# A change to a kernel

A Trainium2 kernel in Tile. Each change is traced through the code before it is run; then its result is given, and at the end why.

## The inputs

From the reference program:

~~~python
kernel_name = 'mk_gnn_resnorm_d1_gnn_r8_220b8f'
_drawn_inputs = setup_inputs
def setup_inputs(seed: int=0):
    np.random.seed(seed)
    _w = jnp.asarray
    def _rec_inputs():
        import jax
        import jax.numpy as jnp
        _gk = jax.random.key(seed)
        x = -0.0005121 + 1.001 * jax.random.normal(jax.random.fold_in(_gk, 1), (6250, 64), jnp.float32)
        _s = jax.random.randint(jax.random.fold_in(_gk, 2), (100000,), 0, 6250, jnp.int32)
        _d = jax.random.randint(jax.random.fold_in(_gk, 3), (100000,), 0, 6250, jnp.int32)
        _loop = jnp.arange(6250, dtype=jnp.int32)
        src = jnp.concatenate([_s, _d, _loop])
        dst = jnp.concatenate([_d, _s, _loop])
        _o = jnp.argsort(dst, stable=True)
        src = src[_o]
        dst = dst[_o]
        edge_attr_64 = -8.16379e-05 + 0.999858 * jax.random.normal(jax.random.fold_in(_gk, 11), (206250, 64), jnp.float32)
        return (x, src, dst, edge_attr_64)
    x, src, dst, edge_attr_64 = _rec_inputs()
    def _L0_gnn_setup():
        import jax, jax.numpy as jnp
        import numpy as np
        N = 6250
        EG = 200000
        IN = 64
        OUT = 64
        H = 4
        D = OUT // H
        key = jax.random.key(seed)
        ks = jax.random.split(key, 12)
        s = 1.0 / np.sqrt(IN)
        return {'x': jax.random.normal(ks[0], (N, IN), jnp.float32), 'edge_attr': jax.random.normal(ks[1], (EG, IN), jnp.float32), 'edge_index': jax.random.randint(ks[2], (2, EG), 0, N, jnp.int32), 'Wq': jax.random.uniform(ks[3], (OUT, IN), jnp.float32, -s, s), 'bq': jax.random.uniform(ks[4], (OUT,), jnp.float32, -s, s), 'Wk': jax.random.uniform(ks[5], (OUT, IN), jnp.float32, -s, s), 'bk': jax.random.uniform(ks[6], (OUT,), jnp.float32, -s, s), 'We': jax.random.uniform(ks[7], (OUT, IN), jnp.float32, -s, s), 'be': jax.random.uniform(ks[8], (OUT,), jnp.float32, -s, s), 'Wv': jax.random.uniform(ks[9], (OUT, IN), jnp.float32, -s, s), 'bv': jax.random.uniform(ks[10], (OUT,), jnp.float32, -s, s)}
    _L0_gnn_all = _L0_gnn_setup()
    _L0_gnn_in = {k: v for k, v in _L0_gnn_all.items() if k in ('Wq', 'bq', 'Wk', 'bk', 'We', 'be', 'Wv', 'bv')}
    del _L0_gnn_all
    return {'x': x, 'src': src, 'dst': dst, 'edge_attr_64': edge_attr_64, 'L0_gnn_Wq': _L0_gnn_in['Wq'], 'L0_gnn_bq': _L0_gnn_in['bq'], 'L0_gnn_Wk': _L0_gnn_in['Wk'], 'L0_gnn_bk': _L0_gnn_in['bk'], 'L0_gnn_We': _L0_gnn_in['We'], 'L0_gnn_be': _L0_gnn_in['be'], 'L0_gnn_Wv': _L0_gnn_in['Wv'], 'L0_gnn_bv': _L0_gnn_in['bv']}
def setup_inputs(seed=0):
    import zlib
    import numpy as np
    out = dict(_drawn_inputs(seed))
    spreads = {}
    factors = {'L0_gnn_bq': 2.919}
    for name, (base, spread) in spreads.items():
        noise = np.random.default_rng([zlib.crc32(name.encode()), seed]).standard_normal(out[name].shape)
        drawn = base * np.exp(spread * noise) if base else spread * noise
        out[name] = jnp.asarray(drawn.astype(out[name].dtype))
    for name, factor in factors.items():
        out[name] = (out[name] * factor).astype(out[name].dtype)
    return out
~~~

## The kernel

This version passes the check below. Parts that the changes do not touch are left out, as marked.

~~~python
from contextlib import ExitStack
import concourse.bass as bass
import concourse.tile as tile
from concourse import mybir
from concourse._compat import with_exitstack
F32 = mybir.dt.float32
BF16 = mybir.dt.bfloat16
I32 = mybir.dt.int32
AF = mybir.ActivationFunctionType
OP = mybir.AluOpType
AX = mybir.AxisListType
P = 128
N = 6250
C = 64
H = 4
D = C // H
E = 206250
T = -(-E // P)
G = 8
NG = -(-T // G)
STEPS = [(g, 2) for g in range(0, NG - 8, 2)] + [(g, 1) for g in range(NG - 8, NG)]
NS = len(STEPS)
NR2 = 112
ONES = NS - 8
LG = 2
RG = 16
NB = 50
NR = P * NB
RING = 8
STEP = 31
SLACK = 27
BATCHES = 16, 32, 47
KEYS = 26 * 8
W = 42
CB = 10
KVB = 5
XG = 4
TB = 4
PAD = N
SPARE = N + 1
TABLES = 4
BIG = N // P
REST = N - BIG * P
def tiles_of(g):
    return min(G, T - g * G)
def tiles_in(s):
    return sum(tiles_of(g) for g in groups_of(s))
def groups_of(s):
    return range(STEPS[s][0], STEPS[s][0] + STEPS[s][1])
AHEAD = 3
BATCH = 4
FIRST = 2 * AHEAD + 1
LAST = (NG - FIRST + 1) // 4
CUTS = 0, 4, 7, 10, 13, 16, 19, 22, 25
MOST = 4
PIECES = (0, 1), (2, 3), (4, 5), (6, 7)
def place_of(g):
    s = max(s for s in range(NS) if STEPS[s][0] <= g)
    return s, (g - STEPS[s][0]) * G
def is_picked(g, j):
    return g % 2 == 1 and FIRST <= g < FIRST + 4 * LAST and j >= tiles_of(g) - 2
def about_where(g):
    return STEP * g + g // 32
def layer_norm(nc, pool, acc, p, b):
    mean = pool.tile([P, b], F32, name="mean")[:p]
    nc.vector.tensor_reduce(mean, acc, axis=AX.X, op=OP.add)
    nc.vector.tensor_scalar(mean, mean, 1.0 / C, None, op0=OP.mult)
    nc.vector.tensor_sub(acc, acc, mean[:, :, None].to_broadcast([p, b, C]))
    sq = pool.tile([P, b, C], F32, name="sq")[:p]
    nc.scalar.activation(sq, acc, AF.Square)
    var = pool.tile([P, b], F32, name="var")[:p]
    nc.vector.tensor_reduce(var, sq, axis=AX.X, op=OP.add)
# ... lines 73 to 77 left out
def tile_gnn(ctx: ExitStack, tc: tile.TileContext, x, xT, wT, bias, beT, weT, eT, src, src_rows, dst,
             dst_rows, out):
    nc = tc.nc
    consts = ctx.enter_context(tc.tile_pool(name="consts", bufs=1))
    dram = ctx.enter_context(tc.tile_pool(name="dram", bufs=1, space=bass.MemoryType.DRAM))
    ctx.enter_context(tc.manual_schedule())
    kv_tab = dram.tile([NR, 2 * C], F32, name="kv_tab")
    q3_tab = dram.tile([NR, 3 * C], BF16, name="q3_tab")
    key_tab = dram.tile([NR2, 2 * G * P], BF16, name="key_tab")
    kv_v = kv_tab.rearrange("(p b) c -> p b c", p=P)
    q3_v = q3_tab.rearrange("(p b) (i c) -> p b i c", p=P, i=3)
    src_i = consts.tile([P, T], I32, name="src_i")
    dst_i = consts.tile([P, T], I32, name="dst_i")
    kvs = [consts.tile([P, 2 * G, 2 * C], F32, name=f"kv{i}") for i in range(KVB)]
    def kv_of(g):
        s = max(s for s in range(NS) if STEPS[s][0] <= g)
        j = (g - STEPS[s][0]) * G
        return kvs[s % KVB][:, j:j + G, :]
    diff = consts.tile([P, P], I32, name="diff")
    nc.gpsimd.iota(diff, pattern=[[1, P]], base=0, channel_multiplier=-1)
    row_i = consts.tile([P, 1], I32, name="row_i")
    nc.gpsimd.iota(row_i, pattern=[[0, 1]], base=0, channel_multiplier=1)
    ident = consts.tile([P, P], F32, name="ident")
    ident_b = consts.tile([P, P], BF16, name="ident_b")
    row = consts.tile([P, 1], F32, name="row")
    row3 = consts.tile([P, 1], F32, name="row3")
    from_row = consts.tile([P, 1], F32, name="from_row")
    upper = consts.tile([P, 1], F32, name="upper")
    half_b = consts.tile([P, 1], BF16, name="half_b")
    row_b = consts.tile([P, 1], BF16, name="row_b")
    minus_row3 = consts.tile([P, 1], F32, name="minus_row3")
    one_p = consts.tile([P, 1], F32, name="one_p")
    ones_b = consts.tile([3, P], BF16, name="ones_b")
    key = consts.tile([P, T, 2], BF16, name="key")
    key_i = consts.tile([P, KEYS], I32, name="key_i")
    base = consts.tile([2, NR2], I32, name="base")
    above = consts.tile([P, 7, 32], F32, name="above")
    below = consts.tile([P, 7, 32], F32, name="below")
    n_wide = consts.tile([1, 1], I32, name="n_wide")
    we_sb = consts.tile([P, 2 * C], F32, name="we_sb")
    be_p = consts.tile([3, G, C], BF16, name="be_p")
    wkv = consts.tile([P, 2, 2 * C], F32, name="wkv")
    w2 = consts.tile([P, 2 * C], F32, name="w2")
    bkv_p = consts.tile([3, 2, 2 * C], BF16, name="bkv_p")
    parts = consts.tile([P, NB // 2, 3, 2, C], BF16, name="parts")
    be_col = consts.tile([P, 1], F32, name="be_col")
    acc = consts.tile([P, RING, C], F32, name="acc")
    loads = ctx.enter_context(tc.tile_pool(name="loads", bufs=4))
    windows = ctx.enter_context(tc.tile_pool(name="windows", bufs=8))
    B = BIG + 1
    y = consts.tile([P, B, C], F32, name="y")
# ... lines 129 to 133 left out
    ET, QW, at = {}, {}, {}
    SRC, FROM, ODD, KB, TO = ({} for _ in range(5))
    def fetch_edges(q):
        lo, hi = q * LG * G // 2, min((q + 1) * LG * G, T) // 2
        et = loads.tile([P, LG * G // 2, P], F32, name="et")
        nc.sync.dma_start(et[:, :hi - lo, :], eT[:, lo:hi, :])
        for g in range(q * LG, min((q + 1) * LG, NG)):
            ET[g] = et[:, (g % LG) * G // 2:(g % LG + 1) * G // 2, :]
    def fetch_queries(g):
        if g % RG == 0:
            for i in range(2):
                _, vs = nc.values_load_multi_w_load_instructions(
                    base[i:i + 1, g // 2:(g + RG) // 2], engines=[mybir.EngineType.SP], min_val=0,
                    max_val=N, skip_runtime_bounds_check_because="the least of some destinations")
                for k, v in enumerate(vs):
                    at[g + 2 * k + i] = v
        QW[g] = windows.tile([3 * W, C], BF16, name="qw")
        nc.sync.dma_start(QW[g], q3_tab[bass.ds(at[g], W), :].rearrange("n (i c) -> (n i) c", i=3))
    def fetch_sources(m, pool):
        if m < LAST:
            SRC[m] = pool.tile([P, BATCH * P], I32, name="srcs")
            nc.sync.dma_start(SRC[m], src_rows[m:m + 1, :].to_broadcast([P, BATCH * P]))
    def sources(m, from_, odd):
        if m < LAST:
            FROM[m], ODD[m] = from_, odd
            nc.scalar.activation(FROM[m], SRC[m], AF.Identity, bias=from_row, scale=0.5)
            nc.vector.tensor_scalar(ODD[m], SRC.pop(m), 1, None, op0=OP.bitwise_and)
    def fetch_keys(g, pool):
        n = tiles_of(g) * P
        KB[g] = pool.tile([3 * W, G * P], BF16, name="kb", bufs=4)
        nc.sync.dma_start(KB[g][:, :n], key_tab[g // 2:g // 2 + 1, g % 2 * G * P:][:, :n]
                          .to_broadcast([3 * W, n]))
    def onehot_rows(g, to):
        n = tiles_of(g)
        TO[g] = to
        nc.scalar.activation(TO[g][:, :n, :],
                             KB.pop(g)[:, :n * P].rearrange("p (j e) -> p j e", j=n),
                             AF.Square, bias=minus_row3[:3 * W])
    def onehot_rows_rest(g):
        n = tiles_of(g)
        nc.scalar.activation(TO[g][:, :n, :], TO[g][:, :n, :], AF.Relu, bias=one_p[:3 * W],
                             scale=-1.0)
    def keys(t0):
        n = min(KEYS, T - t0)
        nc.vector.tensor_scalar(key_i[:, :n], dst_i[:, t0:t0 + n], P - 1, None, op0=OP.bitwise_and)
        nc.vector.tensor_copy(key[:, t0:t0 + n], key_i[:, :n, None].to_broadcast([P, n, 2]))
    with tc.tile_pool(name="nodes", bufs=1) as nodes, \
            tc.tile_pool(name="chunks", bufs=2) as chunks, \
            tc.tile_pool(name="npsum", bufs=4, space=bass.MemoryType.PSUM) as npsum:
        nc.vector.memset(acc, 0.0)
        about_i = nodes.tile([NG // 2, 2], I32, name="about_i")
        nc.gpsimd.iota(about_i, pattern=[[STEP, 2]], base=0, channel_multiplier=2 * STEP)
        from_i = nodes.tile([P, 7, 32], I32, name="from_i")
        nc.gpsimd.iota(from_i, pattern=[[32 * STEP + 1, 7], [STEP, 32]], base=P - SLACK,
                       channel_multiplier=0)
        over_i = nodes.tile([P, 6], I32, name="over_i")
        nc.gpsimd.iota(over_i, pattern=[[-16, 6]], base=-16, channel_multiplier=1)
        three_i = nodes.tile([P, W], I32, name="three_i")
        nc.gpsimd.iota(three_i, pattern=[[-3, W]], base=-3, channel_multiplier=1)
        src_x = nodes.tile([P, XG * G], I32, name="src_x")
        nc.scalar.dma_start(src_x, src[:, :XG * G])
        w_sb = nodes.tile([C + 1, 3 * C], F32, name="w_sb")
# ... lines 196 to 198 left out
        tab = tables.enter_context(tc.tile_pool(name="tables", bufs=1))
        xT_sb = tab.tile([C + 1, NR], F32, name="xT_sb")
        rows_i = tab.tile([NR2, 2, G * P], I32, name="rows_i")
        key_rows = tab.tile([NR2, 2, G * P], BF16, name="key_rows")
# ... lines 203 to 211 left out
        bkv_all = nodes.tile([P, 2 * C], F32, name="bkv_all")
        nc.sync.dma_start(bkv_all, bias[:, :2 * C].to_broadcast([P, 2 * C]))
        bkv_sb = nodes.tile([3, 2 * C], F32, name="bkv_sb")
        nc.sync.dma_start(bkv_sb, bias[:, :2 * C].to_broadcast([3, 2 * C]))
        be_sb = nodes.tile([3, C], F32, name="be_sb")
# ... lines 217 to 223 left out
        XS = [x_rows[:, g * G:(g + 1) * G, :] for g in range(XG)]
# ... lines 225 to 232 left out
        about = nodes.tile([NG // 2, 2], F32, name="about")
        nc.vector.tensor_copy(about, about_i)
        over = nodes.tile([P, 6], F32, name="over")
        nc.vector.tensor_scalar(over, over_i, -0.5, None, op0=OP.is_gt)
        more32 = nodes.tile([P, 1], F32, name="more32")
        nc.vector.tensor_reduce(more32, over, axis=AX.X, op=OP.add)
        nc.vector.tensor_scalar(about, about, more32[:NG // 2], None, op0=OP.add)
        three = nodes.tile([P, W], F32, name="three")
        nc.vector.tensor_scalar(three, three_i, -0.5, None, op0=OP.is_gt)
        nc.vector.tensor_reduce(row3, three, axis=AX.X, op=OP.add)
# ... lines 243 to 251 left out
        def three_parts(out_, values, n, times):
            part = nodes.tile([3, n], BF16, name="part", bufs=2)
            mask = nodes.tile([3, 1], F32, name="mask", bufs=2)
            cut = nodes.tile([3, n], F32, name="cut", bufs=2)
            nc.vector.memset(cut, 0.0)
            for i in range(3):
                nc.vector.tensor_copy(part, values)
                nc.vector.tensor_scalar(mask, row[:3], float(i), None, op0=OP.is_equal)
                nc.vector.scalar_tensor_tensor(cut, part, mask, cut, op0=OP.mult, op1=OP.add)
                if i < 2:
                    nc.vector.tensor_sub(values, values, part)
            nc.vector.tensor_copy(out_, cut[:, None, :].to_broadcast([3, times, n]))
        def weights():
            nc.vector.tensor_scalar(wkv[:, :, :C], wkv[:, :, :C], 1.0 / D ** 0.5, None, op0=OP.mult)
            nc.vector.tensor_scalar(bkv_all[:, :C], bkv_all[:, :C], 1.0 / D ** 0.5, None, op0=OP.mult)
            nc.vector.tensor_add(w2, wkv[:, 0], wkv[:, 1])
            nc.vector.tensor_scalar(bkv_sb[:, :C], bkv_sb[:, :C], 1.0 / D ** 0.5, None, op0=OP.mult)
        most = nodes.tile([NR2, 2], F32, name="most")
        least = nodes.tile([NR2, 2], F32, name="least")
        def destinations():
            turned = npsum.tile([2, NR2], F32, name="ps")
# ... lines 273 to 276 left out
            off = nodes.tile([NG // 2, 2], F32, name="off")
            nc.vector.tensor_sub(about, least[:NG // 2], about)
            nc.vector.tensor_scalar(off, about, SLACK + 0.5, None, op0=OP.is_gt)
            nc.vector.tensor_add(most[:NG // 2], most[:NG // 2], off)
            nc.vector.tensor_scalar(off, about, -SLACK - 0.5, None, op0=OP.is_lt)
            nc.vector.tensor_add(most[:NG // 2], most[:NG // 2], off)
            wide = nodes.tile([NR2, 1], F32, name="wide")
            nc.vector.tensor_reduce(wide, most, axis=AX.X, op=OP.add)
            one = nodes.tile([NR2, 1], F32, name="one")
            nc.vector.memset(one, 1.0)
# ... lines 287 to 289 left out
            nc.sync.dma_start(key_tab, key_rows.rearrange("p i e -> p (i e)"))
            return wide, one
        def masks():
            nc.vector.tensor_scalar(from_i, from_i, P - 1, None, op0=OP.bitwise_and)
            from_f = nodes.tile([P, 7, 32], F32, name="from_f")
            nc.vector.tensor_copy(from_f, from_i)
            nc.vector.tensor_scalar(above, from_f, row, None, op0=OP.is_le)
            nc.vector.tensor_scalar(below, from_f, row, None, op0=OP.is_gt)
        q3 = nodes.tile([P, NB, 3, C], BF16, name="q3")
        late = []
        def rest_of_q():
            q, two = late.pop(0)
            nc.scalar.activation(q3[:, two, 1], q, AF.Copy)
            nc.vector.tensor_sub(q3[:, two, 2], q, q3[:, two, 1])
        for i in range(NB // CB):
            bs = slice(i * CB, (i + 1) * CB)
            kv_sb = chunks.tile([P, CB, 2 * C], F32, name="kv_sb")
            for b in range(0, CB, 2):
                two = slice(i * CB + b, i * CB + b + 2)
                ps = npsum.tile([P, 2, 3 * C], F32, name="ps")
                for u in range(2):
                    c0 = (i * CB + b + u) * P
                    nc.tensor.matmul(ps[:, u, :], xT_sb[:, c0:c0 + P], w_sb, start=True, stop=True)
                nc.scalar.activation(kv_sb[:, b:b + 2, :], ps[:, :, :2 * C], AF.Copy)
                q = ps[:, :, 2 * C:]
                nc.scalar.activation(q3[:, two, 0], q, AF.Copy)
                nc.vector.tensor_sub(q, q, q3[:, two, 0])
                late.append((q, two))
                if len(late) > 1:
                    rest_of_q()
                if i == 3 and b == 0:
                    nc.vector.tensor_reduce(most, rows_i, axis=AX.X, op=OP.max)
                if i == 3 and b == 6:
                    nc.vector.tensor_reduce(least, rows_i, axis=AX.X, op=OP.min)
            nc.sync.dma_start(kv_v[:, bs, :], kv_sb)
            if i == 0:
# ... lines 326 to 331 left out
        pw = npsum.tile([1, 1], F32, name="ps")
        nc.tensor.matmul(pw, wide, one, start=True, stop=True)
        nc.vector.tensor_copy(n_wide, pw)
        tables.close()
        later = ExitStack()
        late_pool = later.enter_context(tc.tile_pool(name="later", bufs=1))
        x_nodes = late_pool.tile([P, NB, C], F32, name="x_nodes")
# ... lines 339 to 351 left out
        def x_turned(g, h):
            tp = npsum.tile([P, 2, P], F32, name="tp", bufs=2)
            for u in range(2):
                j = 4 * h + 2 * u
                nc.tensor.transpose(tp[:, u, :], XS[g][:, j:j + 2, :].rearrange("p j c -> p (j c)"),
                                    ident)
            xe = nodes.tile([P, 2, P], F32, name="xe", bufs=2)
            nc.scalar.activation(xe, tp, AF.Copy)
            return xe
        def first_kv(g, h, xe):
            pv = npsum.tile([P, 4, 2 * C], F32, name="pv", bufs=2)
            for u in range(2):
                nc.tensor.matmul(pv[:, 2 * u:2 * u + 2, :], xe[:, u, :], wkv, start=True, stop=True)
            nc.vector.tensor_add(kv_of(g)[:, 4 * h:4 * h + 4, :], pv,
                                 bkv_all[:, None, :].to_broadcast([P, 4, 2 * C]))
        def parts_of_x(i, part):
            us = slice(i * 5, (i + 1) * 5)
            xu = x_nodes.rearrange("p (u t) c -> p u t c", t=2)[:, us]
            if part == 2:
                nc.vector.tensor_sub(parts[:, us, 2], xu, parts[:, us, 1])
            else:
                nc.scalar.activation(parts[:, us, part], xu, AF.Copy)
                if part == 0:
                    nc.vector.tensor_sub(xu, xu, parts[:, us, 0])
        order = [(g, h) for g in range(XG) for h in range(2)]
        xe = x_turned(*order[0])
        for i, gh in enumerate(order):
            following = x_turned(*order[i + 1]) if i + 1 < len(order) else None
            first_kv(*gh, xe)
            xe = following
# ... lines 382 to 397 left out
    def edge_values(pe, et, n):
        nc.tensor.matmul(pe[:, :n, :], ones_b, be_p[:, :n, :], start=True, stop=False,
                         skip_group_check=True)
        for u in range(n // 2):
            nc.tensor.matmul(pe[:, 2 * u:2 * u + 2, :], et[:, u, :], we_sb, start=False,
                             stop=u == n // 2 - 1, skip_group_check=True)
    def gather_kv(g, j):
        t = g * G + j
        nc.gpsimd.indirect_dma_start(
            out=kv_of(g)[:, j, :], out_offset=None, in_=kv_tab[:, :],
            in_offset=bass.IndirectOffsetOnAxis(ap=src_i[:, t:t + 1], axis=0))
    for g in range(XG, 2 * KVB):
        for j in range(G):
            if not is_picked(g, j):
                gather_kv(g, j)
    rv = nc.values_load(n_wide[0:1, 0:1], min_val=0, max_val=NR2 * 4)
    with tc.If(rv == 0) as branch:
        with tc.tile_pool(name="work", bufs=2) as work, \
                tc.tile_pool(name="accp", bufs=1) as accp, \
                tc.tile_pool(name="fixed", bufs=1, space=bass.MemoryType.PSUM) as fixed, \
                tc.tile_pool(name="psum", bufs=1, space=bass.MemoryType.PSUM) as psum:
            OH, OF, EB, TERM, MSG, SCORE, HOT = ({} for _ in range(7))
            still = fixed.tile([P, 4 * P], F32, name="still")
            col = still[:, :C].bitcast(BF16)
            block2 = still[:, C:C + NB].bitcast(BF16).rearrange("p (b c) -> p b c", c=2)
            nc.tensor.transpose(col, row_b[:, 0:1].to_broadcast([P, P]), ident_b)
            nc.tensor.transpose(still[:, C:C + NB].bitcast(BF16), half_b[:2 * NB].to_broadcast([2 * NB, P]),
                                ident_b[:2 * NB, :2 * NB])
            room = fixed.tile([P, 4 * P], F32, name="room")
            pa = room[:, :C]
            rooms = room[:, 4 * C:].rearrange("p (j c) -> p j c", j=2)
            px = [fixed.tile([P, 4 * P], F32, name=f"pick{k}") for k in range(2)]
            xs = [accp.tile([P, 4 * P], F32, name=f"x{k}") for k in range(2)]
            ee = fixed.tile([P, G // 2, P], F32, name="ee")
            qq = fixed.tile([P, G // 2, P], F32, name="qq")
            qe = [fixed.tile([P, G, C], F32, name=f"qe{k}") for k in range(2)]
            def pairs(ap):
                return ap.rearrange("p (a b) -> p a b", b=2)
            def from_odd():
                return (work.tile([P, BATCH * P], BF16, name="from"),
                        work.tile([P, BATCH * P], I32, name="odd"))
            def pieces(g):
                return [(g // 4, c) for c in PIECES[g % 4]] if 0 <= g < 4 * LAST else []
            def hots(m, c):
                lo, hi = CUTS[c], CUTS[c + 1]
                HOT[m, c] = work.tile([P, MOST, BATCH * P], BF16, name="hot", bufs=4)
                shape = [P, hi - lo, BATCH * P // 2, 2]
                nc.vector.tensor_tensor(
                    HOT[m, c][:, :hi - lo].rearrange("p b (a c) -> p b a c", c=2),
                    pairs(FROM[m])[:, None].to_broadcast(shape),
                    block2[:, lo:hi, None, :].to_broadcast(shape), op=OP.is_equal)
            def picks(todo):
                for mc in todo:
                    m, c = mc
                    for u in range(CUTS[c], CUTS[c + 1]):
                        for k in range(3):
                            nc.tensor.matmul(px[m % 2], parts[:, u, k].rearrange("p t c -> p (t c)"),
                                             HOT[mc][:, u - CUTS[c], :], start=u == 0 and k == 0,
                                             stop=u == NB // 2 - 1 and k == 2)
                for mc in todo:
                    HOT.pop(mc)
            def picked(m):
                nc.vector.scalar_tensor_tensor(xs[m % 2], ODD.pop(m), upper, px[m % 2], op0=OP.is_equal,
                                               op1=OP.mult)
            def picked_kv(m, i):
                nc.tensor.matmul(rooms, ones_b, bkv_p, start=True, stop=False, skip_group_check=True)
                for j in range(2):
                    nc.tensor.matmul(rooms[:, j], xs[m % 2][:, (2 * i + j) * P:(2 * i + j + 1) * P], w2,
                                     start=False, stop=j == 1, skip_group_check=True)
            def place_kv(m, i):
                g = FIRST + 4 * m + 2 * i
                n = tiles_of(g)
                nc.scalar.activation(kv_of(g)[:, n - 2:n, :], rooms, AF.Copy)
            def lots(s):
                some = []
                for g in groups_of(s):
                    js = [j for j in range(tiles_of(g)) if not is_picked(g, j)]
                    some += [(g, js[:len(js) // 2]), (g, js[len(js) // 2:])]
                return some
            def release(lot, bank):
                g, js = lot
                seen = kv_of(g)[:, js[0]:js[-1] + 1, C:C + 1].bitcast(BF16)[:, :, 1:]
                nc.tensor.matmul(bank[:1, :len(js)], ident_b[:, :1], seen.rearrange("p j c -> p (j c)"),
                                 start=True, stop=True, skip_group_check=True)
            def gather(lot):
                g, js = lot
                for j in js:
                    gather_kv(g, j)
            def edges(g):
                n = tiles_of(g) // 2
                nc.tensor.matmul(ee[:, :n, :], we_sb, ET[g][:, :n, :], start=True, stop=True)
            def biased(g):
                n = tiles_of(g) // 2
                EB[g] = work.tile([P, G // 2, P], F32, name="eb")
                nc.scalar.activation(EB[g][:, :n], ee[:, :n], AF.Identity, bias=be_col)
            def queries(g):
                n = tiles_of(g)
                for u in range(2):
                    nc.tensor.matmul(qq[u * C:(u + 1) * C, :n // 2, :], QW[g], TO[g][:, u:n:2, :],
                                     start=True, stop=True)
            def terms(g):
                n = tiles_of(g) // 2
                TERM[g] = work.tile([P, G // 2, P], F32, name="term")
                nc.vector.tensor_mul(TERM[g][:, :n], EB.pop(g)[:, :n], qq[:, :n])
            def turn(g):
                for u in range(tiles_of(g) // 2):
                    nc.tensor.transpose(qe[g % 2][:, 2 * u:2 * u + 2, :].rearrange("p j c -> p (j c)"),
                                        TERM[g][:, u, :], ident)
            def onehot_edges(s):
                n, t0 = tiles_in(s), STEPS[s][0] * G
                OH[s] = work.tile([P, 2 * G, P], BF16, name="of")
                shape = [P, n, P // 2, 2]
                nc.vector.tensor_tensor(OH[s].rearrange("p t (a c) -> p t a c", c=2)[:, :n],
                                        pairs(col)[:, None].to_broadcast(shape),
                                        key[:, t0:t0 + n, None, :].to_broadcast(shape),
                                        op=OP.is_equal)
            def products(g):
                n = tiles_of(g)
                prod = work.tile([P, G, C], F32, name="prod", bufs=1)
                nc.vector.tensor_mul(prod[:, :n, :], kv_of(g)[:, :n, :C], qe[g % 2][:, :n, :])
                SCORE[g] = work.tile([P, G, H], F32, name="score", bufs=3)
                score = SCORE[g][:, :n]
                nc.vector.tensor_reduce(score, prod[:, :n, :].rearrange("p g (h d) -> p g h d", h=H),
                                        axis=AX.X, op=OP.add)
                nc.vector.tensor_scalar(score, score, -5.0, 5.0, op0=OP.max, op1=OP.min)
            def weigh(g):
                score = SCORE[g][:, :tiles_of(g)]
                nc.scalar.activation(score, score, AF.Exp)
            def message(g):
                s, k = place_of(g)
                if k == 0:
                    MSG[s] = work.tile([P, 2 * G, C], F32, name="msg")
                n = tiles_of(g)
                nc.vector.tensor_mul(MSG[s][:, k:k + n, :].rearrange("p g (h d) -> p g h d", h=H),
                                     kv_of(g)[:, :n, C:].rearrange("p g (h d) -> p g h d", h=H),
                                     SCORE[g][:, :n, :, None].to_broadcast([P, n, H, D]))
            def widen(s):
                n = tiles_in(s)
                if s <= ONES:
                    OF[s] = work.tile([P, 2 * G, P], F32, name="off", bufs=1)
                else:
                    OF[s] = OF[ONES][:, (s - ONES) % 2 * G:][:, :G]
                nc.scalar.activation(OF[s][:, :n, :], OH.pop(s)[:, :n, :], AF.Copy)
            def pa_of(s):
                return {NS - 3: px[0][:, :C], NS - 2: px[1][:, :C]}.get(s, pa)
            def sums(s, between=None):
                n = tiles_in(s)
                for j in range(n):
                    if j == n // 2 and between is not None:
                        release(*between)
                    nc.tensor.matmul(pa_of(s), OF[s][:, j, :], MSG[s][:, j, :], start=j == 0, stop=j == n - 1,
                                     skip_group_check=True)
            def mask_of(mask, s):
                g = STEPS[s][0]
                return mask[:, g // 32, g % 32:g % 32 + 1]
            def first_row(s):
                return about_where(STEPS[s][0]) - SLACK
            def add(s):
                b = first_row(s) // P
                for k, mask in ((b, above), (b + 1, below)):
                    if 0 <= k < BIG + 1:
                        slot = acc[:, k % RING]
                        nc.vector.scalar_tensor_tensor(slot, pa_of(s), mask_of(mask, s), slot,
                                                       op0=OP.mult, op1=OP.add)
            stats = accp.tile([P, B, 2], F32, name="stats")
            rstd = accp.tile([P, B], F32, name="rstd")
            due = {b: min([s for s in range(NS) if first_row(s) >= (b + 1) * P] + [NS])
                   for b in range(B)}
            assert due[B - 3] <= NS - 4 and due[B - 2] < NS and first_row(NS - 1) // P == B - 1
            assert BATCHES[-1] == B - 2
            def close(b):
                slot = acc[:, b % RING]
                nc.vector.tensor_copy(y[:, b, :], slot)
                if b + RING < B:
                    n = P if b + RING < BIG else REST
                    nc.sync.dma_start(slot[:n], x[(b + RING) * P:(b + RING) * P + n, :])
            def spreads(b):
                six = work.tile([P, 6], F32, name="six")
                nc.vector.bn_stats(six, y[:, b, :])
                nc.vector.bn_aggr(stats[:, b, :], six)
            def roots(lo, hi):
                nc.vector.tensor_scalar(rstd[:, lo:hi], stats[:, lo:hi, 1], 1e-5, None, op0=OP.add)
                nc.scalar.activation(rstd[:, lo:hi], rstd[:, lo:hi], AF.Sqrt)
            def scales(lo, hi):
                nc.vector.reciprocal(rstd[:, lo:hi], rstd[:, lo:hi])
            def norm(b):
                nc.vector.tensor_scalar(y[:, b, :], y[:, b, :], stats[:, b, 0:1], rstd[:, b:b + 1],
                                        op0=OP.subtract, op1=OP.mult)
                n = P if b < BIG else REST
                nc.sync.dma_start(out[b * P:b * P + n, :], y[:n, b, :])
            def last_add(s):
                nc.vector.scalar_tensor_tensor(y[:, B - 1, :], pa, mask_of(above, s), y[:, B - 1, :],
                                               op0=OP.mult, op1=OP.add)
            closed, scaled, normed = 0, 0, 0
            step_of = {g: s for s in range(NS) for g in groups_of(s)}
            ends = {groups_of(s)[-1]: s for s in range(NS)}
            fetch_sources(1, work)
            for g in range(4, 6):
                fetch_keys(g, work)
            fetch_edges(2)
            for g in range(2):
                edges(g)
                biased(g)
                queries(g)
                terms(g)
            turn(0)
            edges(2)
            biased(2)
            for mc in pieces(0):
                hots(*mc)
            for g in range(NG + 1):
                now, before = g < NG, g > 0
                i, m = g % 4, g // 4
                todo, ahead = pieces(g), pieces(g + 1)
                free = px[(m + 1) % 2]
                first, second, third, going = None, None, None, []
                if now and g >= 2:
                    s = step_of[g]
                    going = lots(s + KVB - 1) if s + KVB - 1 < NS else []
                    if g == groups_of(s)[0]:
                        going = going[:2]
                        first, second = going or (None, None)
                    else:
                        going = going[2:]
                        second, third = going or (None, None)
                if g % LG == 0 and g + 3 * LG < NG:
                    fetch_edges(g // LG + 3)
                if i == 0 and m:
                    fetch_sources(m + 1, work)
                if g + 4 < NG:
                    fetch_queries(g + 4)
                if g + 6 < NG:
                    fetch_keys(g + 6, work)
                done = ends.get(g - 3)
                if NG - 2 <= g < NG:
                    message(g - 1)
                if g == NG - 1:
                    add(NS - 4)
                    add(NS - 3)
                if now:
                    products(g)
                for mc in ahead[:1]:
                    hots(*mc)
                if done is not None and g < NG - 1:
                    add(done)
                if i == 0 and 0 < m <= LAST:
                    picked(m - 1)
                if g + 1 < NG:
                    turn(g + 1)
                if g + 2 < NG:
                    queries(g + 2)
                if g + 3 < NG:
                    edges(g + 3)
                if i in (1, 3) and 4 <= g < 4 * LAST + 4:
                    picked_kv(m - 1, i // 2)
                if first is not None:
                    release(first, px[m % 2] if i == 0 else free)
                picks(todo)
                if second is not None:
                    release(second, free)
                if g - 2 in ends and g < NG - 1:
                    sums(ends[g - 2], third and (third, free))
                if g == NG - 2:
                    sums(NS - 3)
                if g == NG - 1:
                    sums(NS - 2)
                if i in (0, 2) and 6 <= g < 4 * LAST + 6:
                    place_kv((g - 6) // 4, (g - 6) % 4 // 2)
                if g + 4 < NG:
                    onehot_rows(g + 4, work.tile([3 * W, G, P], BF16, name="to", bufs=4))
                    onehot_rows_rest(g + 4)
                if NG - 3 <= g < NG:
                    widen(ends[g])
                if now:
                    weigh(g)
                else:
                    add(NS - 2)
                if g - 1 in ends and g - 1 < NG - 3:
                    widen(ends[g - 1])
                if g + 3 < NG:
                    biased(g + 3)
                if i == 2 and g < 4 * LAST:
                    sources(m + 1, *from_odd())
                if before and not NG - 2 <= g < NG:
                    message(g - 1)
                for lot in going:
                    gather(lot)
                for h in ([g] if g < NG - 3 else []) + ([g + 1] if NG - 4 <= g < NG - 1 else []):
                    if h not in ends:
                        continue
                    s = ends[h]
                    t0 = STEPS[s][0] * G
                    for t in range(t0, t0 + tiles_in(s)):
                        if t and t % KEYS == 0:
                            keys(t)
                    onehot_edges(s)
                for mc in ahead[1:]:
                    hots(*mc)
                if g + 2 < NG:
                    terms(g + 2)
                if done is not None:
                    while closed < B - 2 and due[closed] <= done + 1:
                        close(closed)
                        spreads(closed)
                        closed += 1
                    if closed in BATCHES and closed > scaled:
                        roots(scaled, closed)
                        scales(scaled, closed)
                        scaled = closed
                    for _ in range(3):
                        if normed < scaled:
                            norm(normed)
                            normed += 1
            sums(NS - 1)
            close(B - 2)
            spreads(B - 2)
            assert normed == B - 2
            roots(B - 2, B - 1)
            close(B - 1)
            last_add(NS - 1)
            spreads(B - 1)
            roots(B - 1, B)
# ... lines 720 to 723 left out
    with branch.Else():
        sums = [dram.tile([NR, C], F32, name=f"sums{i}") for i in range(TABLES)]
        with tc.tile_pool(name="gconsts", bufs=1) as gc, \
                tc.tile_pool(name="gloads", bufs=3) as loads, \
                tc.tile_pool(name="ggath", bufs=3) as gath, \
                tc.tile_pool(name="gwork", bufs=1) as work, \
                tc.tile_pool(name="gpsum", bufs=2, space=bass.MemoryType.PSUM) as psum:
            zeros = gc.tile([P, CB * C], F32, name="zeros")
# ... lines 732 to 736 left out
            q_tab = dram.tile([NR, C], F32, name="q_tab")
            q_sb = gc.tile([P, NB, C], F32, name="q_sb")
            parts = gc.tile([P, NB, 3, C], BF16, name="parts")
# ... lines 740 to 743 left out
            upto = gc.tile([P, P], F32, name="upto")
            nc.vector.tensor_scalar(upto, diff, 0.0, None, op0=OP.is_le)
            spare = gc.tile([P, 1], F32, name="spare")
            nc.vector.tensor_scalar(spare, row, float(SPARE), None, op0=OP.add)
            dst_f = gc.tile([P, T], F32, name="dst_f")
            nc.vector.tensor_copy(dst_f, dst_i)
            dst_s = gc.tile([P, T], F32, name="dst_s")
            nc.vector.tensor_scalar(dst_s, dst_f, spare, None, op0=OP.subtract)
            ET, Q, AGG, IDX = {}, {}, {}, {}
            def load(g):
                n = tiles_of(g) // 2
                ET[g] = loads.tile([P, G // 2, P], F32, name="get")
                nc.sync.dma_start(ET[g][:, :n, :], eT[:, g * G // 2:g * G // 2 + n, :])
            def gather(g, j):
                if j == 0:
                    Q[g] = gath.tile([P, G, C], F32, name="gq")
                t = g * G + j
                if g >= 2 * KVB or is_picked(g, j):
                    gather_kv(g, j)
                nc.gpsimd.indirect_dma_start(
                    out=Q[g][:, j, :], out_offset=None, in_=q_tab[:, :],
                    in_offset=bass.IndirectOffsetOnAxis(ap=dst_i[:, t:t + 1], axis=0))
            def scatter(g, j):
                nc.gpsimd.indirect_dma_start(
                    out=sums[(g * G + j) % TABLES][:, :],
                    out_offset=bass.IndirectOffsetOnAxis(ap=IDX[g][:, j:j + 1], axis=0),
                    in_=AGG[g][:, j, :], in_offset=None, compute_op=OP.add)
            def compute(g):
                n = tiles_of(g)
                t0 = g * G
                same = work.tile([P, G, P], F32, name="same")
                count = work.tile([P, G], F32, name="count")
                for b in range(n // 4):
                    pb = psum.tile([P, 4, P], F32, name="gpb")
                    for i in range(4):
                        t = t0 + 4 * b + i
                        nc.tensor.transpose(pb[:, i, :], dst_f[:, t:t + 1].to_broadcast([P, P]), ident)
                    for i in range(4):
                        j = 4 * b + i
# ... lines 783 to 785 left out
                rows = work.tile([P, G], F32, name="rows")
                nc.vector.scalar_tensor_tensor(rows[:, :n], count[:, :n], 1.0, dst_s[:, t0:t0 + n],
                                               op0=OP.is_equal, op1=OP.mult)
                IDX[g] = work.tile([P, G], I32, name="idx", bufs=3)
                nc.vector.tensor_scalar(IDX[g][:, :n], rows[:, :n], spare, None, op0=OP.add)
                pe = psum.tile([P, G, C], F32, name="gpe")
                edge_values(pe, ET[g], n)
                prod = work.tile([P, G, C], F32, name="gprod")
                nc.vector.tensor_mul(prod[:, :n, :], kv_of(g)[:, :n, :C], Q[g][:, :n, :])
                nc.vector.tensor_mul(prod[:, :n, :], prod[:, :n, :], pe[:, :n, :])
                score = work.tile([P, G, H], F32, name="gscore")
                nc.vector.tensor_reduce(score[:, :n, :],
                                        prod[:, :n, :].rearrange("p g (h d) -> p g h d", h=H),
                                        axis=AX.X, op=OP.add)
                nc.vector.tensor_scalar(score[:, :n, :], score[:, :n, :], -5.0, 5.0,
                                        op0=OP.max, op1=OP.min)
                nc.scalar.activation(score[:, :n, :], score[:, :n, :], AF.Exp)
                AGG[g] = work.tile([P, G, C], F32, name="agg", bufs=2)
                msg = work.tile([P, G, C], F32, name="gmsg")
                nc.vector.tensor_mul(msg[:, :n, :].rearrange("p g (h d) -> p g h d", h=H),
                                     kv_of(g)[:, :n, C:].rearrange("p g (h d) -> p g h d", h=H),
                                     score[:, :n, :, None].to_broadcast([P, n, H, D]))
                pa = psum.tile([P, G, C], F32, name="gpa")
                for j in range(n):
                    nc.tensor.matmul(pa[:, j, :], same[:, j, :], msg[:, j, :], start=True, stop=True)
                nc.scalar.activation(AGG[g][:, :n, :], pa[:, :n, :], AF.Copy)
            for g in range(2):
                load(g)
# ... lines 814 to 825 left out
        with tc.tile_pool(name="last", bufs=1) as last:
            B = BIG + 1
            def both(move, side, ap):
                move(side[:, :BIG, :], ap[:P * BIG, :].rearrange("(p n) c -> p n c", p=P))
                move(side[:REST, BIG, :], ap[P * BIG:N, :])
            acc = last.tile([P, B, C], F32, name="gacc")
            nc.vector.memset(acc[:, BIG, :], 0.0)
            both(nc.sync.dma_start, acc, x)
            for i, s in enumerate(sums):
                part = last.tile([P, B, C], F32, name="part", bufs=2)
# ... lines 836 to 841 left out
def kernel(x, src, dst, edge_attr_64, L0_gnn_Wq, L0_gnn_bq, L0_gnn_Wk, L0_gnn_bk,
# ... lines 843 to 846 left out
    def padded(a, n, value=0):
        a = np.asarray(a)
        return np.concatenate([a, np.full((n - a.shape[0], *a.shape[1:]), value, a.dtype)])
    def whole(a):
        return np.ascontiguousarray(np.asarray(a))
    x = whole(x)
    edges = padded(edge_attr_64, P * T).reshape(T // 2, 2, P, C)
# ... lines 854 to 869 left out
    args = [nc.dram_tensor(n, a.shape, mybir.dt.from_np(a.dtype), kind="ExternalInput").ap()
            for n, a in arrays.items()]
    args.append(nc.dram_tensor("out", (N, C), F32, kind="ExternalOutput").ap())
# ... lines 873 to 876 left out
~~~

## The check

Each version is built for the chip and then run in the instruction-level simulator with its race detector on. The run must end, and the outputs must be finite and agree with the reference within bounds. A version can fail by a data race, a semaphore race, a deadlock, NaN or inf, wrong values, a read of memory that it has not written, or a refusal by the build. The simulator fills memory that was never written with NaN and refuses most reads of bytes that still belong to an earlier tile. Tile gives a tile its slot at its first write; tiles of one tag take their slots in the order in which the code first writes them, while other ready work may be reordered; a deadlock over slots is found when the kernel is built.

## Change 1, to the kernel above

~~~diff
--- before.py
+++ after.py
@@ -416,7 +416,7 @@
                 tc.tile_pool(name="accp", bufs=1) as accp, \
                 tc.tile_pool(name="fixed", bufs=1, space=bass.MemoryType.PSUM) as fixed, \
                 tc.tile_pool(name="psum", bufs=1, space=bass.MemoryType.PSUM) as psum:
-            OH, OF, EB, TERM, MSG, SCORE, HOT = ({} for _ in range(7))
+            OH, EB, TERM, MSG, SCORE, HOT = ({} for _ in range(6))
             still = fixed.tile([P, 4 * P], F32, name="still")
             col = still[:, :C].bitcast(BF16)
             block2 = still[:, C:C + NB].bitcast(BF16).rearrange("p (b c) -> p b c", c=2)
@@ -424,7 +424,9 @@
             nc.tensor.transpose(still[:, C:C + NB].bitcast(BF16), half_b[:2 * NB].to_broadcast([2 * NB, P]),
                                 ident_b[:2 * NB, :2 * NB])
             room = fixed.tile([P, 4 * P], F32, name="room")
-            pa = room[:, :C]
+            def of_three(bank):
+                return bank[:, :3 * C].rearrange("p (c i) -> p c i", i=3)
+            pa = of_three(room)
             rooms = room[:, 4 * C:].rearrange("p (j c) -> p j c", j=2)
             px = [fixed.tile([P, 4 * P], F32, name=f"pick{k}") for k in range(2)]
             xs = [accp.tile([P, 4 * P], F32, name=f"x{k}") for k in range(2)]
@@ -526,27 +528,30 @@
             def message(g):
                 s, k = place_of(g)
                 if k == 0:
-                    MSG[s] = work.tile([P, 2 * G, C], F32, name="msg")
+                    MSG[s] = work.tile([P, 2 * G, C, 3], F32, name="msg")
                 n = tiles_of(g)
-                nc.vector.tensor_mul(MSG[s][:, k:k + n, :].rearrange("p g (h d) -> p g h d", h=H),
+                nc.vector.tensor_mul(MSG[s][:, k:k + n, :, 0].rearrange("p g (h d) -> p g h d", h=H),
                                      kv_of(g)[:, :n, C:].rearrange("p g (h d) -> p g h d", h=H),
                                      SCORE[g][:, :n, :, None].to_broadcast([P, n, H, D]))
-            def widen(s):
+            def split(s):
                 n = tiles_in(s)
-                if s <= ONES:
-                    OF[s] = work.tile([P, 2 * G, P], F32, name="off", bufs=1)
-                else:
-                    OF[s] = OF[ONES][:, (s - ONES) % 2 * G:][:, :G]
-                nc.scalar.activation(OF[s][:, :n, :], OH.pop(s)[:, :n, :], AF.Copy)
+                msg = MSG[s][:, :n]
+                for i in range(2):
+                    nc.vector.tensor_sub(msg[:, :, :, i + 1], msg[:, :, :, i],
+                                         msg.bitcast(BF16)[:, :, :, 2 * i + 1])
             def pa_of(s):
-                return {NS - 3: px[0][:, :C], NS - 2: px[1][:, :C]}.get(s, pa)
+                return {NS - 3: of_three(px[0]), NS - 2: of_three(px[1])}.get(s, pa)
             def sums(s, between=None):
                 n = tiles_in(s)
                 for j in range(n):
                     if j == n // 2 and between is not None:
                         release(*between)
-                    nc.tensor.matmul(pa_of(s), OF[s][:, j, :], MSG[s][:, j, :], start=j == 0, stop=j == n - 1,
+                    nc.tensor.matmul(pa_of(s), OH[s][:, j, :], MSG[s][:, j].bitcast(BF16)[:, :, 1::2], start=j == 0, stop=j == n - 1,
                                      skip_group_check=True)
+            def total(s):
+                t = work.tile([P, C], F32, name="total")
+                nc.vector.tensor_reduce(t, pa_of(s), axis=AX.X, op=OP.add)
+                return t
             def mask_of(mask, s):
                 g = STEPS[s][0]
                 return mask[:, g // 32, g % 32:g % 32 + 1]
@@ -554,10 +559,11 @@
                 return about_where(STEPS[s][0]) - SLACK
             def add(s):
                 b = first_row(s) // P
+                t = total(s)
                 for k, mask in ((b, above), (b + 1, below)):
                     if 0 <= k < BIG + 1:
                         slot = acc[:, k % RING]
-                        nc.vector.scalar_tensor_tensor(slot, pa_of(s), mask_of(mask, s), slot,
+                        nc.vector.scalar_tensor_tensor(slot, t, mask_of(mask, s), slot,
                                                        op0=OP.mult, op1=OP.add)
             stats = accp.tile([P, B, 2], F32, name="stats")
             rstd = accp.tile([P, B], F32, name="rstd")
@@ -586,7 +592,7 @@
                 n = P if b < BIG else REST
                 nc.sync.dma_start(out[b * P:b * P + n, :], y[:n, b, :])
             def last_add(s):
-                nc.vector.scalar_tensor_tensor(y[:, B - 1, :], pa, mask_of(above, s), y[:, B - 1, :],
+                nc.vector.scalar_tensor_tensor(y[:, B - 1, :], total(s), mask_of(above, s), y[:, B - 1, :],
                                                op0=OP.mult, op1=OP.add)
             closed, scaled, normed = 0, 0, 0
             step_of = {g: s for s in range(NS) for g in groups_of(s)}
@@ -631,6 +637,7 @@
                 done = ends.get(g - 3)
                 if NG - 2 <= g < NG:
                     message(g - 1)
+                    split(ends[g - 1])
                 if g == NG - 1:
                     add(NS - 4)
                     add(NS - 3)
@@ -642,19 +649,19 @@
                     add(done)
                 if i == 0 and 0 < m <= LAST:
                     picked(m - 1)
+                if first is not None:
+                    release(first, px[m % 2] if i == 0 else free)
+                if g + 3 < NG:
+                    edges(g + 3)
+                if i in (1, 3) and 4 <= g < 4 * LAST + 4:
+                    picked_kv(m - 1, i // 2)
+                picks(todo)
+                if second is not None:
+                    release(second, free)
                 if g + 1 < NG:
                     turn(g + 1)
                 if g + 2 < NG:
                     queries(g + 2)
-                if g + 3 < NG:
-                    edges(g + 3)
-                if i in (1, 3) and 4 <= g < 4 * LAST + 4:
-                    picked_kv(m - 1, i // 2)
-                if first is not None:
-                    release(first, px[m % 2] if i == 0 else free)
-                picks(todo)
-                if second is not None:
-                    release(second, free)
                 if g - 2 in ends and g < NG - 1:
                     sums(ends[g - 2], third and (third, free))
                 if g == NG - 2:
@@ -666,20 +673,18 @@
                 if g + 4 < NG:
                     onehot_rows(g + 4, work.tile([3 * W, G, P], BF16, name="to", bufs=4))
                     onehot_rows_rest(g + 4)
-                if NG - 3 <= g < NG:
-                    widen(ends[g])
                 if now:
                     weigh(g)
                 else:
                     add(NS - 2)
-                if g - 1 in ends and g - 1 < NG - 3:
-                    widen(ends[g - 1])
                 if g + 3 < NG:
                     biased(g + 3)
                 if i == 2 and g < 4 * LAST:
                     sources(m + 1, *from_odd())
                 if before and not NG - 2 <= g < NG:
                     message(g - 1)
+                    if g - 1 in ends:
+                        split(ends[g - 1])
                 for lot in going:
                     gather(lot)
                 for h in ([g] if g < NG - 3 else []) + ([g + 1] if NG - 4 <= g < NG - 1 else []):
~~~

### Trace

1. The diff, hunk by hunk.
 - `OF` goes from the dictionaries.
 - `of_three(bank)` views columns 0..191 of a bank as [P, 64, 3], and `pa` becomes that view of `room`.
 - `message` writes component 0 of `MSG[s]`, now [P, 16, 64, 3] F32 under tag "msg".
 - `widen` (tag "off") is replaced by `split`, two subtractions into components 1 and 2.
 - `sums` multiplies `OH[s]` (tag "of") by bf16 halves of `MSG[s]`. `total` (tag "total") reduces over i.
 - `add` and `last_add` use `total(s)` instead of PSUM.
 - In the loop `split` calls are added, release/edges/picked_kv/picks move ahead of turn/queries, and both `widen` calls go.

2. Constants. T = 1612, NG = 202, `STEPS` has 97 steps of two groups and 8 of one, so NS = 105 and ONES = 97. Steps 97..104 are groups 194..201. Group 201 has 4 tiles.

3. Are the three parts right? `msg.bitcast(BF16)` turns the last dimension 3 into 6, so index `2*i+1` is the high half of component i. Component 1 is v minus its truncated top half, and component 2 repeats this. `[:, :, 1::2]` selects halves 1, 3 and 5, giving [P, 64, 3]. Three pieces of 8 significant bits hold an fp32 significand. The one-hot is exact in bf16, and the reduction over i restores the sum in fp32. All halves are written: component 0 by `message`, 1 and 2 by `split`, before `sums`. The values close.

4. Operands. Both matmul operands are bf16 and the output has 192 fp32 columns in one bank. `split` takes two SBUF inputs from the same partitions. `total` reads one PSUM input and writes SBUF. These are legal for their engines.

5. Does the wider `pa` overlap `rooms`? `pa` takes columns 0..191 and `rooms` 256..511 of the same bank. The Trainium skill's PSUM page says a `first_mm` clears the bits of the whole bank, so two open groups would harm each other. `picked_kv` is issued complete before `sums`, and the only matmul within `sums` is `release`, into a pick bank. The groups do not interleave.

6. Moved PE work. `edges(g+3)` overwrites `ee` after `biased(g+2)` of the preceding trip. At i = 0 the first release goes to `px[m % 2]`, which `picks(todo)` then restarts at u = 0, while `picked(m-1)` reads the other bank. `turn(g+1)` needs `terms(g+1)` from the previous trip. Nothing is lost by this move alone.

7. Space. "msg" grows from 8192 to 24576 bytes, "off" frees 8192 and "total" adds 512: a growth of 8704.
 Printed consts: `src_i`, `dst_i`, `key` padded 19392; kvs 40960; diff and identities 1280; key_i and base 1280; masks 1792; we_sb, be_p, wkv, w2, bkv_p 3584; parts 19200; acc 2048; y 12544; small ones 608. That is 102688.
 Loads and windows add 16384 and 1024.
 Work: from 2048, odd 4096, hot 16384, srcs 4096, kb 8192, eb 4096, term 4096, of 8192, prod 2048, score 384, msg 24576, to 8192, six 64, total 512, hence 86976. Accp: 4736.
 Sum 211808, against about 208 KiB: about 1,000 bytes remain. Lines 129 to 133 are left out and could hold more, so this fits by what is printed, without certainty.

8. Is the lifetime of "of" still covered by two slots? Formerly `OH.pop(s)` was last read by `widen(s)`; now the last reader is `sums(s)` on TensorE, which comes later.
 First trips: `onehot_edges(0)` is issued at the end of trip 1, `split(0)` in trip 2, `sums(0)` in trip 3, `onehot_edges(1)` at the end of trip 3 and `onehot_edges(2)` at the end of trip 5. Step 2 takes step 0's slot after `sums(0)`.
 A middle trip: step s is built at the end of 2s+1 and used at 2s+3, with step s+2 built at 2s+5. Two slots suffice.

9. The tail runs differently, by `([g] if g < NG - 3 else []) + ([g + 1] if NG - 4 <= g < NG - 1 else [])`. With NG = 202:
 - trip 197 builds step 100;
 - trip 198 builds steps 101 and 102, for groups 198 and 199;
 - trip 199 builds step 103, trip 200 step 104.
 `sums(ends[g - 2])` gives step 99 in trip 198, step 100 in trip 199, step 101 in trip 200.
 Step 101 takes the slot of step 99, whose `sums(99)` is already issued in trip 198. Step 102 takes the slot of step 100, whose reader `sums(100)` is not issued until trip 199. The removed code called `widen(ends[g - 1])` for step 100 in trip 198, before those one-hots, and so freed it.

10. Can the late `sums(100)` still run? On VectorE, trip 198 ends with `onehot_edges(101)`, `onehot_edges(102)`, then `terms(200)` from `if g + 2 < NG: terms(g + 2)`. On TensorE, trip 199 issues `turn(200)` before `sums(100)`. `turn(200)` reads `TERM[200]`.
 So `onehot_edges(102)` waits for `sums(100)`; `sums(100)` stands behind `turn(200)`; `turn(200)` waits for `terms(200)`; and `terms(200)` stands behind `onehot_edges(102)`. The skill's PSUM page describes the VectorE queue as strict FIFO, and its TensorE page says matmuls keep program order. That is a closed cycle if the written order holds.

11. Could reordering dissolve it? If `terms(200)` were hoisted above the blocked one-hot, the chain would open. The kernel enters `tc.manual_schedule()`, which points to the written order being kept. Its exact treatment of a blocked slot is not printed, so some doubt remains. Trip 199 repeats the shortage: step 103 wants step 101's slot, freed only by `sums(101)` in trip 200.

12. "msg" in the tail: `message(199)` in trip 200 opens step 102 after `sums(100)` in trip 199, and `message(200)` in trip 201 follows `sums(101)`. Two slots suffice there.

13. Weighing. Arithmetic, banks and operands hold. The space sum is tight but fits as printed. The slot cycle over "of" in trips 198 and 199 does not depend on data and would be met while the kernel is built. The forecast is a deadlock, with a space refusal as the lesser alternative.

Verdict before the run: it deadlocks (chance of passing: 14 in 100).

### Result

The version deadlocked.

~~~text
DeadlockException: Deadlock detected!
Tile of_18895 (needed by I-18896, InstTensorTensor from kernel.py::512) is waiting for a slot of tag 'of' (without tag= or offset=, a tile's tag is its name) of pool 'work' (bufs=2); all of that tag's slots are held by of_18844, of_18893.
If the tiles on a line above must be live at the same time, raise bufs= for their tag or give some of them another tag.
  line 878, in kernel: with tile.TileContext(nc) as tc:
~~~

## Trying a fix

Steps 9 and 10 found it: `of_18895` is step 102's tile, and its holders `of_18844` and `of_18893` are steps 100 and 101. The repair tried here holds several one-group steps without a third 4096-byte buffer, since step 7 leaves about 1,000 bytes.

~~~diff
--- before.py
+++ after.py
@@ -508,5 +508,8 @@
             def onehot_edges(s):
                 n, t0 = tiles_in(s), STEPS[s][0] * G
-                OH[s] = work.tile([P, 2 * G, P], BF16, name="of")
+                if s < ONES or (s - ONES) % 2 == 0:
+                    OH[s] = work.tile([P, 2 * G, P], BF16, name="of")
+                else:
+                    OH[s] = OH[s - 1][:, G:]
                 shape = [P, n, P // 2, 2]
                 nc.vector.tensor_tensor(OH[s].rearrange("p t (a c) -> p t a c", c=2)[:, :n],
~~~

Steps 97 to 104 need half a tile each, so they share tiles in pairs. Pair 101/102 follows `sums(98)` of trip 197. Pair 103/104, opened in trip 199, follows `sums(100)`, whose `turn(200)` needs only `terms(200)` of trip 198, no longer blocked. Step 104 needs no new slot. No byte is added. The remaining risks are the tight space total and an unseen fault behind the deadlock; a pass is likely. Chance of passing: 82 in 100.

The patched version passed the check.

The pass confirms the forecast: sharing tiles in pairs cures the fault for the check, without a chip run. It drops no part of the change and forces no order.

"`turn(200)` needs only `terms(200)`" is false: it also overwrites `qe[0]`, read by `products(198)`, earlier in trip 198. Also false is "need half a tile each": step 104 has 4 tiles, a quarter. The margin of about 1,000 bytes counts the printed lines alone; left-out lines 129 to 133 could take some of it.

## Why change 1 failed

The deciding rule is the one that the message and the check state: a new tile waits until one of its tag's two slots is free, and a wait that can never end is refused at the build.

In the passing kernel, `widen(ends[g - 1])` copied step 100 into "off" in trip 198, before the two one-hots of that trip, so its "of" slot was free in time.

On a chip. The build stops while the instructions are being ordered, so no program exists and nothing reaches a chip.

The trace in hindsight. The forecast was right. Steps 9 and 10 decided it, and their trips and step numbers recount correctly. Step 10 is inexact in "trip 198 ends with": three `norm` calls follow `terms(200)` on VectorE, which leaves the cycle as it is.

Step 11 is false in "If `terms(200)` were hoisted above the blocked one-hot, the chain would open." Trip 199 also issues `add(99)` on VectorE, since `ends.get(196)` is 99. It reads `pa` through `total`, and `sums(100)` overwrites `pa`. So `sums(100)` would still wait behind `onehot_edges(102)`.

Step 7's total of 211808 recounts for the printed lines; whether everything fits rested on the left-out lines too. The patched version adds no tile, and its pass settles that the space suffices. Step 11's doubt about reordering is settled by the message: the build did not escape the cycle.

To carry over. When a change makes the last reader of a rotating tile come later, as removing an early copy does, check whether that reader waits for anything that stands behind the allocation that needs the tile's slot, especially in tail trips that allocate twice.
